# A change to a kernel

A Trainium2 kernel in raw Bass. Each change is traced through the code before it is run; then its result is given, and at the end why.

## The inputs

The reference program's inputs, by name, type and shape:

~~~text
x: float32 [64, 32, 512]
cond_128: float32 [64, 128]
fside_S_0: float32 [32]
L0_cond_W0: float32 [128, 128]
L0_cond_b0: float32 [128]
L0_cond_W1: float32 [128, 128]
L0_cond_b1: float32 [128]
L0_cond_W2: float32 [128, 8]
L0_cond_b2: float32 [8]
L0_cond_weight: float32 [8, 32, 32, 1]
L0_cond_bias_k: float32 [8, 32]
L0_attn_in_proj_w: float32 [10304, 512]
L0_attn_conv_weight: float32 [6144, 4]
L0_attn_conv_bias: float32 [6144]
L0_attn_dt_bias: float32 [64]
L0_attn_A_log: float32 [64]
L0_attn_D: float32 [64]
L0_attn_norm_weight: float32 [4096]
L0_attn_out_proj_w: float32 [512, 4096]
L0_cond2_weight: float32 [32, 8, 9]
L0_cond2_c_weight: float32 [32, 128]
L0_ffn_weight: float32 [512, 512]
L0_ffn_bias: float32 [512]
L0_ffn_centroids: float32 [64, 512]
L0_ffn_assignments: int32 [512]
~~~

## The kernel

This version passes the check below. Parts that the changes do not touch are left out, as marked.

~~~python
from contextlib import ExitStack
import concourse.bass as bass
from concourse import mybir
from concourse.alu_op_type import AluOpType as ALU
F32 = mybir.dt.float32
FR = mybir.dt.float32r
I32 = mybir.dt.int32
ACT = mybir.ActivationFunctionType
AX = mybir.AxisListType
NT = 16
NS = 32
XP = 520
RW = 3
RO = 2
C_ID, C_U, C_GM, C_WM, C_ONE, C_R, C_V, C_B4, C_T16, C_IOTA, C_END = 0, 128, 256, 384, 512, 640, 768, 800, 804, 820, 821
P_CW, P_CB, P_D, P_NW, P_B0, P_B1, P_DTB, P_AL, P_FS, P_END = 0, 192, 240, 272, 304, 305, 306, 307, 308, 309
ATANH = (0.3333333366025886, 0.19999853166420317, 0.14296178984803795, 0.10853288028800023, 0.11612164156967222)
GELU_IN = 128 + 128 + 64 + 8
class Queue:
    def __init__(self, book, step=1):
        self.items, self.book = [], book
    def wait(self, kind, key):
        self.items.append(("wait", kind, key))
    def op(self, fn, kind=None, key=None, step=1):
        if kind is not None:
            events = self.book.setdefault(kind, {})
            assert key not in events, (kind, key)
            events[key] = (len(events) + 1) * step
        self.items.append(("op", fn, kind, step))
    def emit(self, eng, sems):
        seen = {}
        for it in self.items:
            if it[0] == "wait":
                v = self.book[it[1]][it[2]]
                if seen.get(it[1], 0) < v:
                    eng.wait_ge(sems[it[1]], v)
                    seen[it[1]] = v
            else:
                ins = it[1](eng)
                if it[2] is not None:
                    ins.then_inc(sems[it[2]], it[3])
def adaln_attn_ffn_kernel(nc, x, emb, gin, b2, wbank, biask, w_in, w_dt, w_out, prm, cst, cw4, ctxw,
                          w_ffn, b_ffn, asg, x2s, out):
    ctx = ExitStack()
    with ctx:
        def sb(name, shape, dt=F32):
            return ctx.enter_context(nc.sbuf_tensor(name, shape, dt))
# ... lines 48 to 68 left out
        pb = sb("pb", [128, 576])
        xb = sb("xb", [64, 448], FR)
        cb = sb("cb", [128, 2, 512])
        big = sb("big", [128, 9216])
        xs = big[:, 0:2048].rearrange("p (j t) -> p j t", j=4)
        gate = big[:, 2048:4096].rearrange("p (j t) -> p j t", j=4)
        xsd = big[:, 4096:6144].rearrange("p (j t) -> p j t", j=4)
        Mb = big[:, 6144:7168].rearrange("p (b h q t) -> p b h q t", b=2, h=8, q=2)
        Bs = big[:, 8192:8704]
        Cs = big[:, 8704:9216]
        dtx = sb("dtx", [128, 2, 512])
        Lt = sb("Lt", [128, 1024])
        gmt = sb("gmt", [128, 2, 64])
        csel = sb("csel", [64, 128])[:, :]
        y = sb("y", [128, 2, 512])
        yq = sb("yq", [128, 512])
        yg = sb("yg", [128, 512])
        ysum = sb("ysum", [128, 256])
        yss = sb("yss", [128, 2, 128])
        vr = sb("vr", [128, 4])
        rs = sb("rs", [128, 4])
        mh = sb("mh", [128, 2])
        C = sb("C", [128, C_END])
        P = sb("P", [128, P_END])
        AW = sb("AW", [128, NT, 32])
# ... lines 94 to 103 left out
        PS = ctx.enter_context(nc.psum_tensor("PS", [128, 8, 512], F32))
        PP, PT, PG, PY, PO = (0, 1, 4), 2, 3, (5, 6), (7, 7, 5, 6)
        SEG = (7, 6)
# ... lines 107 to 111 left out
        abl2 = xb[:, 192:448].rearrange("p (b t) -> p b t", b=2)
        def bc(a, *shape):
            return a.to_broadcast(list(shape))
        sp.op(lambda e: e.dma_start(gin_t, gin), "ld_g", 0, 16)
# ... lines 116 to 133 left out
        def load_w(u, m):
            q = 10 * u + m
            if q >= RW:
                qq = q - RW
                sp.wait("w_lo", (qq // 10, qq % 10))
                sp.wait("w_hi", (qq // 10, qq % 10))
            sp.op(lambda e: e.dma_start(rw[:, q % RW, :], w_in[(10 * (u % 8) + m)]), f"ld_w{q % RW}", (u, m), 16)
        def load_o(u, j):
            q = 4 * u + j
            if q >= RO:
                qq = q - RO
                sp.wait("o_lo", (qq // 4, qq % 4))
                sp.wait("o_hi", (qq // 4, qq % 4))
            sp.op(lambda e: e.dma_start(ro[:, q % RO, :], w_out[4 * (u % 8) + j]), f"ld_o{q % RO}", (u, j), 16)
        def split_w_hi(u, m):
            q = 10 * u + m
            act.wait(f"ld_w{q % RW}", (u, m))
            if u >= 1:
                act.wait("proj", (2 * u - 1, m))
            act.op(lambda e: e.copy(wh[:, m, :], rw[:, q % RW, :]), "w_hi", (u, m))
        def split_w_lo(u, m):
            q = 10 * u + m
            pool.wait("w_hi", (u, m))
            pool.op(lambda e: e.tensor_tensor(wl[:, m, :], rw[:, q % RW, :], f(wh[:, m, :]), ALU.subtract), "w_lo", (u, m))
        def split_o_hi(u, j):
            q, c = 4 * u + j, P_NW + 4 * (u % 8) + j
            act.wait(f"ld_o{q % RO}", (u, j))
            if u >= 1:
                act.wait("O", (2 * u - 1, 3))
            act.op(lambda e: e.mul(oh[:, j, :], ro[:, q % RO, :], P[:, c:c + 1]), "o_hi", (u, j))
        def split_o_lo(u, j):
            q, c = 4 * u + j, P_NW + 4 * (u % 8) + j
            dve.wait("o_hi", (u, j))
            dve.op(lambda e: e.scalar_tensor_tensor(out=ol[:, j, :], in0=ro[:, q % RO, :], scalar=P[:, c:c + 1],
                                                    in1=f(oh[:, j, :]), op0=ALU.mult, op1=ALU.subtract), "o_lo", (u, j))
# ... lines 169 to 172 left out
        def keep_busy(times):
            pe.wait("ones", 0)
            for _ in range(times):
                pe.op(lambda e: e.matmul(PS[:, PP[0], :], yh[:, 0, 0:128], yh[:, 0, :], start=True, stop=True))
# ... lines 177 to 224 left out
        dve.op(lambda e: e.tensor_copy(big[:, 4096:4224], PS[:, PY[0], 0:128]), "mx", 0)
        dve.wait("mix", 1)
        dve.op(lambda e: e.tensor_copy(attT, PS[0:8, PY[1], 0:64]), "mx", 1)
        keep_busy(1)
        pe.wait("mx", 1)
        pe.op(lambda e: e.matmul(PS[0:64, PG, 64:96], attT, bkt, start=True, stop=True), "mix", 2)
        def mixing_weights_pool(c):
            pool.wait("mx", 0)
            pool.wait("ld_wb", 0)
            tmp = big[:, 1024 * c:1024 * c + 1024].rearrange("p (t o k) -> p t o k", t=4, o=32)
            pool.op(lambda e: e.tensor_tensor(
                tmp, bc(attr[:, 4 * c:4 * c + 4, :].rearrange("p t (o k) -> p t o k", o=1), 128, 4, 32, 8),
                bc(wb.rearrange("p (u o) k -> p u o k", u=1), 128, 4, 32, 8), ALU.mult), "mxp", (c, 8))
            for k in (4, 2, 1):
                dst = tmp[:, :, :, 0:k] if k > 1 else AW[:, 4 * c:4 * c + 4, :].rearrange("p t (o k) -> p t o k", k=1)
                pool.wait("mxp", (c, 2 * k))
                pool.op(lambda e, k=k, dst=dst: e.tensor_tensor(dst, tmp[:, :, :, 0:k], tmp[:, :, :, k:2 * k], ALU.add),
                        "mxp", (c, k))
        def mixing_weights_part(T, c):
            n = c - T
            attp = PS[:, PY[0], 0:128].rearrange("p (t k) -> p t k", t=16)
            tmp = big[:, 256 * T:256 * c].rearrange("p (t o k) -> p t o k", t=n, o=32)
            dve.op(lambda e: e.tensor_tensor(
                tmp, bc(attp[:, T:c, :].rearrange("p t (o k) -> p t o k", o=1), 128, n, 32, 8),
                bc(wb.rearrange("p (u o) k -> p u o k", u=1), 128, n, 32, 8), ALU.mult), "mxt", T)
            dve.wait("mxt", T)
            dve.op(lambda e: e.tensor_reduce(AW[:, T:c, :], tmp, AX.X, ALU.add), "awt", T)
        def bias_split():
            dve.wait("mix", 2)
            dve.op(lambda e: e.tensor_copy(agbh, PS[0:64, PG, 64:96]), "mx", 2)
            dve.wait("mx", 2)
            dve.op(lambda e: e.tensor_tensor(agbl, PS[0:64, PG, 64:96], f(agbh), ALU.subtract), "mx", 3)
        def context_pe():
            pe.wait("ld_cx", 0)
            pe.wait("mx", 0)
            pe.op(lambda e: e.matmul(PS[:, PG, 128:192], yq[:, 0:128], eT, start=True, stop=True), "cx", 0)
        def side_inputs():
            dve.wait("ld_c4", 0)
            dve.op(lambda e: e.tensor_tensor(w4[:, :, :].rearrange("p q o -> p (q o)"), y[:, 1, 0:96], C[:, C_WM:C_WM + 96],
                                             ALU.mult), "w4", 0)
            cxt = yq[:, 128:192].rearrange("p (t b) -> p t b", b=4)
            dve.wait("cx", 0)
            dve.op(lambda e: e.tensor_tensor(cxt, PS[:, PG, 128:192].rearrange("p (t b) -> p t b", b=4),
                                             bc(C[:, C_B4:C_B4 + 4].rearrange("p (o b) -> p o b", o=1), 128, 16, 4), ALU.mult),
                   "cxm", 0)
            dve.wait("cxm", 0)
            dve.op(lambda e: e.tensor_reduce(yq[:, 192:208], cxt, AX.X, ALU.add), "cxm", 1)
            dve.wait("cxm", 1)
            dve.op(lambda e: e.tensor_scalar(cxb[:, :], yq[:, 192:208], P[:, P_FS:P_FS + 1], None, ALU.add), "cxm", 2)
        def dt_weights():
            act.wait("ld_wd", 0)
            act.op(lambda e: e.copy(wdh[:, :], cb[:, 0, 0:256]), "wd", 0)
            dve.wait("wd", 0)
            dve.op(lambda e: e.tensor_tensor(wdl[:, :], cb[:, 0, 0:256], f(wdh[:, :]), ALU.subtract), "wdl", 0)
        def decay_rates():
            dve.wait("ld_p", 0)
            dve.op(lambda e: e.tensor_scalar(s4[:, 0:1], P[:, P_AL:P_AL + 1], 80.0, None, ALU.min), "al", 0)
            act.wait("al", 0)
            act.op(lambda e: e.activation(s4[:, 1:2], s4[:, 0:1], ACT.Exp), "rate", 0)
            dve.wait("rate", 0)
            dve.op(lambda e: e.tensor_scalar(scol[:, :], s4[:, 1:2], -1.0, None, ALU.mult), "al", 1)
        def X_bank(T):
            return (PT, PO[0], PY[1], PP[2], PY[0], PO[0], PY[1], PY[0])[T] if T < 8 else PT
        def X_dve(T):
# ... lines 289 to 292 left out
            dve.op(lambda e: e.tensor_tensor(
                bd.rearrange("p (b o) -> p b o", b=4), bc(AW[:, T:T + 1, :], 128, 4, 32),
                bc(C[:, C_B4:C_B4 + 4].rearrange("p (b o) -> p b o", o=1), 128, 4, 32), ALU.mult), "bd", T)
            dve.wait("mx", 3)
            for b, src, kind in ((abh2, agbh, "ab"), (abl2, agbl, "abl")):
                dve.op(lambda e, b=b, src=src: e.tensor_tensor(
# ... lines 299 to 317 left out
        def X_split(T, dst_h=None):
            a = 128 * (T % 8)
            src = PS[:, X_bank(T), :].rearrange("p (k t) -> p k t", k=4)
            act.wait("X", T)
            act.op(lambda e: e.copy(xh[:, :, a:a + 128], src), "xh", T)
            dve.wait("xh", T)
            dve.op(lambda e: e.tensor_tensor(xl[:, :, a:a + 128], src, f(xh[:, :, a:a + 128]), ALU.subtract), "xl", T)
        def D_bank(b):
            return PT
# ... lines 327 to 340 left out
        def D_chain(b):
            d, x = pb[:, 0:256], pb[:, 256:512]
            bias = P[0:64, P_DTB:P_DTB + 1]
            count = [0]
            def step(fn):
                if count[0]:
                    dve.wait("dch", (b, count[0] - 1))
                dve.op(fn, "dch", (b, count[0]))
                count[0] += 1
# ... lines 350 to 363 left out
            def add_two():
                dve.wait("de", b)
                step(lambda e: e.tensor_scalar(da[:, :], x, 2.0, None, ALU.add))
            def plus_max():
                dve.wait("dre", (b, 1))
                step(lambda e: e.scalar_tensor_tensor(out=dr[:, :], in0=dr[:, :], scalar=2.0, in1=d, op0=ALU.mult, op1=ALU.add))
            def last():
                dve.wait("al", 1)
                dve.wait("dch", (b, count[0] - 1))
                dve.op(lambda e: e.tensor_scalar(da[:, :], dr[:, :], scol[:, :], -120.0, ALU.mult, ALU.max), "dsp", b)
# ... lines 374 to 380 left out
            fns.append(lambda e: e.scalar_tensor_tensor(out=dr[:, :], in0=x, scalar=1.0, in1=da[:, :], op0=ALU.add, op1=ALU.mult))
            return [first, add_two] + [lambda fn=fn: step(fn) for fn in fns] + [plus_max, last]
        def DT_pe(b, free):
            pe.wait("dsp", b)
            for w in free:
                pe.wait(*w)
            for i, src in enumerate((dr[:, 0:128], dr[:, 128:256], da[:, 0:128], da[:, 128:256])):
                fn = lambda e, i=i, src=src: e.transpose(PS[:, SEG[0], 128 * i:128 * i + 128], src, ident)
                pe.op(fn, "DT", b) if i == 3 else pe.op(fn)
        def DT_split(b):
            a = 4 * (b % 2)
            turned = lambda t: t[:, a:a + 4, :].rearrange("p (r i) c -> p i r c", r=2)
            dt, av_ = (PS[:, SEG[0], k:k + 256].rearrange("p (i r c) -> p i r c", i=2, r=2) for k in (0, 256))
            act.wait("DT", b)
            act.op(lambda e: e.copy(turned(dtt), dt), "dtt", b)
            act.op(lambda e: e.copy(turned(ah), av_), "ah", b)
            dve.wait("ah", b)
            dve.op(lambda e: e.tensor_tensor(turned(al), av_, f(turned(ah)), ALU.subtract), "alo", b)
        shared = [("cxm", 0)]
        def who(n):
            return n // 16, (n % 16) // 2, n % 2
        def proj(n, m):
            half, g, tb = who(n)
            u, q, a = n // 2, 10 * n + m, 512 * (n % 2)
            pe.wait("w_hi", (u, m))
            pe.wait("w_lo", (u, m))
            pe.wait("xl", 4 * (2 * half + tb) + 3)
            if q >= 3:
                pn, pm_ = divmod(q - 3, 10)
                if pm_ < 6:
                    pe.wait("tap", (pn, pm_, 2))
                else:
                    pe.wait("ev", (pn, pm_))
            elif q == 2:
                pe.wait("xl", 3)
            bank = PP[q % 3]
            i = 0
            for k in range(4):
                for w, v in ((wh, xh), (wh, xl), (wl, xh)):
                    fn = lambda e, k=k, w=w, v=v, i=i: e.matmul(PS[:, bank, :], w[:, m, 128 * k:128 * k + 128],
                                                                v[:, k, a:a + 512], start=(i == 0), stop=(i == 11))
                    pe.op(fn, "proj", (n, m)) if i == 11 else pe.op(fn)
                    i += 1
        def evac(n, m):
# ... lines 425 to 428 left out
            if m < 6:
                z = 6 * n + m
                if z >= 2:
                    act.wait("silu", divmod(z - 2, 6))
                c = 6 * g + m
                if z == 0:
                    act.wait("mx", 1)
                    act.wait("wd", 0)
                    act.wait("mix", 2)
# ... lines 438 to 450 left out
            for i, d in enumerate((1, 2, 3)):
                w = P[:, P_CW + 4 * c + 3 - d:P_CW + 4 * c + 4 - d]
                dve.op(lambda e, d=d, w=w: e.scalar_tensor_tensor(out=cv[:, :, d:32], in0=pv[:, :, 0:32 - d], scalar=w,
                                                                  in1=cv[:, :, d:32], op0=ALU.mult, op1=ALU.add),
                       "tap", (n, m, i))
                if i < 2:
                    dve.wait("tap", (n, m, i))
        def silu(n, m):
            z = 6 * n + m
            act.wait("tap", (n, m, 2))
            if m < 2:
                if n >= 1:
                    act.wait("G", (n - 1, 3))
                dst = (Bs, Cs)[m]
            else:
                if n >= 1:
                    act.wait("T", (n - 1, 3))
                    act.wait("xsd", (n - 1, 3))
                else:
                    act.wait("mxp", (1, 1))
                dst = xs[:, m - 2, :]
            act.op(lambda e: e.activation(dst, cb[:, z % 2, :], ACT.Silu), "silu", (n, m))
        def xsd_op(n, j):
            half, g, tb = who(n)
            act.wait("silu", (n, 2 + j))
            act.wait(*(("y", (n - 1, 3)) if n >= 1 else ("mxp", (3, 1))))
            c = P_D + 4 * g + j
            act.op(lambda e: e.mul(xsd[:, j, :], xs[:, j, :], P[:, c:c + 1]), "xsd", (n, j))
        def av(n):
            half, g, tb = who(n)
            b = 2 * half + tb
            pool.wait("dtt", b)
            pool.wait("ah", b)
            pool.wait("alo", b)
            if n >= 1:
                pool.wait("O", (n - 1, 3))
            for src, dst, kind in ((ah, avh, "avh"), (al, avl, "avl")):
                pool.op(lambda e, src=src, dst=dst: e.tensor_tensor(
                    dst.rearrange("p (i h t) -> p i h t", i=4, h=8),
                    bc(f(src[:, 4 * tb:4 * tb + 4, 8 * g:8 * g + 8]).rearrange("p i (h o) -> p i h o", o=1), 128, 4, 8, 32),
                    bc(C[:, C_V:C_V + 32].rearrange("p (a b t) -> p a b t", a=1, b=1), 128, 4, 8, 32), ALU.mult), kind, n)
        def seg(n):
# ... lines 493 to 497 left out
            for r in range(2):
# ... lines 499 to 503 left out
                else:
                    pe.wait("xl", 5 + r)
                pe.op(lambda e, r=r: e.matmul(PS[:, SEG[r], :], uf[:, :], avh[:, 512 * r:512 * r + 512], start=True, stop=False))
                pe.op(lambda e, r=r: e.matmul(PS[:, SEG[r], :], uf[:, :], avl[:, 512 * r:512 * r + 512], start=False, stop=True),
                      "seg", (n, r))
        def expo(n):
            for r in range(2):
                act.wait("seg", (n, r))
                if n >= 1:
                    act.wait("M", (n - 1, 3))
                act.op(lambda e, r=r: e.activation(Lt[:, 512 * r:512 * r + 512], PS[:, SEG[r], :], ACT.Exp), "L", (n, r))
        def A(n, i):
            z, a = 4 * n + i, 128 * i
            if i == 0 and n in block_at:
                pe.wait("dre", (block_at[n], 1))
            for m in range(6):
                pe.wait("silu", (n, m))
            if z >= 1:
                pe.wait("dtx", divmod(z - 1, 4))
            if z == 0:
                pe.wait("alo", 0)
            for j in range(4):
                fn = lambda e, j=j: e.transpose(PS[:, PT, 128 * j:128 * j + 128], xs[:, j, a:a + 128], ident)
                pe.op(fn, "T", (n, i)) if j == 3 else pe.op(fn)
            pe.wait(*shared[0])
            shared[0] = ("Gm", (n, i))
            pe.op(lambda e: e.matmul(PS[:, PG, 128 * (i % 2):128 * (i % 2) + 128], Bs[:, a:a + 128], Cs[:, a:a + 128],
                                     start=True, stop=True), "G", (n, i))
        def A_dve(n, i):
            half, g, tb = who(n)
            z, r = 4 * n + i, i % 2
            dve.wait("T", (n, i))
            dve.wait("dtt", 2 * half + tb)
            if z >= 2:
                dve.wait("Y", divmod(z - 2, 4))
            dve.op(lambda e: e.tensor_tensor(
                dtx[:, r, :].rearrange("p (h c) -> p h c", h=8), PS[:, PT, :].rearrange("p (h c) -> p h c", h=8),
                bc(dtt[:, 4 * tb + i, 8 * g:8 * g + 8].rearrange("p (h o) -> p h o", o=1), 128, 8, 64), ALU.mult), "dtx", (n, i))
            dve.wait("G", (n, i))
            if z >= 2:
                dve.wait("M", divmod(z - 2, 4))
            for q in range(2):
                p, c = slice(64 * q, 64 * q + 64), 64 * q
                fn = lambda e, p=p, c=c: e.tensor_tensor(gmt[p, r, :], PS[p, PG, 128 * r + c:128 * r + c + 64],
                                                         C[p, C_GM + c:C_GM + c + 64], ALU.mult)
                dve.op(fn, "Gm", (n, i)) if q else dve.op(fn)
        def M_dve(n, i):
            r = i % 2
            if i >= 2 or n >= 1:
                dve.wait("Y", divmod(4 * n + i - 2, 4))
            dve.wait("L", (n, i // 2))
            dve.wait("Gm", (n, i))
            dve.op(lambda e: e.tensor_tensor(
                Mb[:, r], bc(Lt[:, 256 * i:256 * i + 256].rearrange("p (h o t) -> p h o t", h=8, o=1), 128, 8, 2, 32),
                bc(gmt[:, r, :].rearrange("p (o q t) -> p o q t", o=1, q=2), 128, 8, 2, 32), ALU.mult), "M", (n, i))
        def Y(n, i):
            z, r = 4 * n + i, i % 2
            pe.wait("M", (n, i))
            pe.wait("dtx", (n, i))
            if i == 2:
                pe.wait("y", (n, 1))
            if i == 0:
                pe.wait("L", (n, 1))
                if n >= 1:
                    pe.wait("acc", (n - 1, 3))
                else:
                    pe.wait("xl", 7)
            for h in range(8):
                for q in range(2):
                    c, p = 64 * (h % 2), slice(64 * q, 64 * q + 64)
                    fn = lambda e, h=h, q=q, c=c, p=p: e.matmul(
                        PS[c:c + 64, PY[q], 256 * r + 64 * (h // 2):256 * r + 64 * (h // 2) + 64],
                        dtx[p, r, 64 * h:64 * h + 64], Mb[p, r, h], start=True, stop=True)
                    pe.op(fn, "Y", (n, i)) if h == 7 and q else pe.op(fn)
        def y_dve(n, i):
            z, r, a = 4 * n + i, i % 2, 128 * i
            dve.wait("Y", (n, i | 1))
            for j in range(4):
                dve.wait("xsd", (n, j))
            if z == 0:
                dve.wait("cx", 0)
            if z == 1:
                dve.wait("w4", 0)
            if z >= 2:
                dve.wait("yq", divmod(z - 2, 4))
                dve.wait("yg", divmod(z - 2, 4))
            dve.op(lambda e: e.tensor_tensor(y[:, r, :].rearrange("p (j q t) -> p j q t", j=4, q=2),
                                             PS[:, PY[0]:PY[0] + 2, 256 * r:256 * r + 256].rearrange("p q (j t) -> p j q t", j=4),
                                             xsd[:, :, a:a + 128].rearrange("p j (q t) -> p j q t", q=2), ALU.add), "y", (n, i))
            dve.wait("y", (n, i))
            for m in range(6, 10):
                dve.wait("ev", (n, m))
            if z >= 1:
                dve.wait("yl", divmod(z - 1, 4))
            dve.op(lambda e: e.tensor_tensor(yg[:, :].rearrange("p (j t) -> p j t", j=4),
                                             y[:, r, :].rearrange("p (j t) -> p j t", j=4),
                                             gate[:, :, a:a + 128], ALU.mult), "yg", (n, i))
        def y_act(n, i):
            z, r = 4 * n + i, i % 2
            act.wait("y", (n, i))
            if z == 0:
                act.wait("cxm", 2)
            if z >= 1:
                act.wait("ys1", divmod(z - 1, 4))
            act.op(lambda e: e.activation(yq[:, :], y[:, r, :], ACT.Square), "yq", (n, i))
            act.wait("yg", (n, i))
            act.wait("seg", (n, 1))
            if z >= 2:
                act.wait("O", divmod(z - 2, 4))
            act.op(lambda e: e.copy(yh[:, r, :], yg[:, :]), "yh", (n, i))
        def y_pool(n, i):
            z, r = 4 * n + i, i % 2
            pool.wait("yq", (n, i))
            if z >= 1:
                pool.wait("ys2", divmod(z - 1, 4))
            pool.op(lambda e: e.tensor_tensor(ysum[:, :], yq[:, 0:256], yq[:, 256:512], ALU.add), "ys1", (n, i))
            pool.wait("ys1", (n, i))
            if z >= 2:
                pool.wait("S", divmod(z - 2, 4))
            pool.op(lambda e: e.tensor_tensor(yss[:, r, :], ysum[:, 0:128], ysum[:, 128:256], ALU.add), "ys2", (n, i))
            pool.wait("yh", (n, i))
            pool.op(lambda e: e.tensor_tensor(yl[:, r, :], yg[:, :], f(yh[:, r, :]), ALU.subtract), "yl", (n, i))
        def S(n, i):
            z, r = 4 * n + i, i % 2
            pe.wait("ys2", (n, i))
            pe.wait(*shared[0])
            shared[0] = ("var", (n, i))
            pe.op(lambda e: e.matmul(PS[:, PG, 256 + 128 * r:384 + 128 * r], yss[:, r, :], C[:, C_ONE:C_ONE + 128],
                                     start=True, stop=True), "S", (n, i))
        def rstd_dve(n, i):
            z, r = 4 * n + i, i % 2
            dve.wait("S", (n, i))
            if z >= 4:
                dve.wait("rs", divmod(z - 4, 4))
            dve.op(lambda e: e.tensor_scalar(vr[:, i:i + 1], PS[:, PG, 256 + 128 * r:257 + 128 * r], 1.0 / 512.0, 1e-5,
                                             ALU.mult, ALU.add), "var", (n, i))
        def rstd_pool(n, i):
            z = 4 * n + i
            pool.wait("var", (n, i))
            pool.wait("mh", 0)
            if z >= 4:
                pool.wait("acc", divmod(z - 4, 4))
            pool.op(lambda e: e.tensor_tensor(rs[:, i:i + 1], vr[:, i:i + 1], mh[:, 0:1], ALU.pow), "rs", (n, i))
        def O(n, i):
            z, r, u = 4 * n + i, i % 2, n // 2
            pe.wait("yh", (n, i))
            pe.wait("yl", (n, i))
            pe.wait("o_lo", (u, 3))
            if i == 0:
                pe.wait("L", (n, 0))
            elif i == 1:
                pe.wait("acc", (n, 0))
            else:
                pe.wait("y", (n, 3))
            q = 0
            for j in range(4):
                for v, w in ((yh, oh), (yh, ol), (yl, oh)):
                    fn = lambda e, j=j, v=v, w=w, q=q: e.matmul(PS[:, PO[i], :], v[:, r, 128 * j:128 * j + 128], w[:, j, :],
                                                                start=(q == 0), stop=(q == 11))
                    pe.op(fn, "O", (n, i)) if q == 11 else pe.op(fn)
                    q += 1
        def add_out(n, i):
            half, g, tb = who(n)
            T, r = 8 * half + 4 * tb + i, i % 2
            dve.wait("O", (n, i))
            dve.wait("rs", (n, i))
            dve.wait("X", T)
            if n >= 2 and g >= 1:
                dve.wait("acc", (n - 2, i))
            dve.op(lambda e: e.scalar_tensor_tensor(out=acc[:, T, 4:516], in0=PS[:, PO[i], :], scalar=rs[:, i:i + 1],
                                                    in1=acc[:, T, 4:516], op0=ALU.mult, op1=ALU.add), "acc", (n, i))
        dve.wait("ld_wb", 0)
        dve.wait("mx", 0)
        mixing_weights_part(0, 1)
        bias_split()
# ... lines 679 to 682 left out
        for T in range(4):
            X_pe(T, [("mx", 1)] if T else [("sx", 0)])
            keep_busy((4, 1, 1, 0)[T])
            if T == 0:
                X_split(0)
                X_dve(2)
                split_w_hi(0, 0)
            if T == 1:
                X_dve(3)
                dt_weights()
            if T >= 1:
                X_split(T)
                split_w_hi(0, T)
        context_pe()
        keep_busy(4)
        pool.wait("bd", 3)
        for T in range(4):
            split_w_lo(0, T)
        mixing_weights_pool(1)
        decay_rates()
        pace0 = (0, 4, 3, 3, 3, 0, 0, 1, 4, 4)
        pace = (0, 0, 1, 1, 3, 0, 0, 1, 4, 4)
        block_at = {0: 1, 15: 2, 16: 3}
        def X_tile(T, n):
            free = [{4: ("mx", 0), 5: ("xl", 1), 6: ("xl", 2), 7: ("xl", 4)}.get(T, ("xl", T - 1))]
            if n >= 1:
                free.append(("dtx", (n - 1, 3)))
            X_pe(T, free)
            X_split(T)
        chain = []
        def stage(n):
            real, prev = n < NS, n >= 1
            b = block_at.get(n)
            if n == 0:
                chain.extend(D_chain(0))
            for m in range(10 if real else 7):
                lag = 1
                if n == 0 and m == 1:
                    X_dve(4)
                    X_dve(5)
                if n + 1 in block_at and n >= 1 and m in (6, 7):
                    X_dve(4 * block_at[n + 1] + m - 6)
                if b is not None and m in (3, 4):
                    X_dve(4 * b + m - 1)
                if prev:
                    when = dict(O=(1, 3, 4, 5), rstd=(2, 4, 5, 6), acc=(2, 4, 5, 6)) if real else dict(O=(1, 2, 3, 4), rstd=(2, 3, 4, 5),
                                                                                                   acc=(2, 3, 4, 5))
                    at = lambda kind: [i for i in range(4) if when[kind][i] == m]
                    for i in at("rstd"):
                        rstd_dve(n - 1, i)
                        rstd_pool(n - 1, i)
                    for i in {0: (0,), 1: (1,), 3: (2, 3)}.get(m, ()):
                        y_dve(n - 1, i)
                        y_act(n - 1, i)
                        y_pool(n - 1, i)
                    if m <= 1:
                        A_dve(n - 1, m + 2)
                        M_dve(n - 1, m + 2)
                    for i in at("acc"):
                        add_out(n - 1, i)
                if real:
                    if m == 6:
                        av(n)
                        if n == 0:
                            side_inputs()
                    if m == 8:
                        A_dve(n, 0)
                    if m == 9:
                        M_dve(n, 0)
                        A_dve(n, 1)
                        M_dve(n, 1)
                for _ in range((pace0 if n == 0 else pace)[m]):
                    if chain:
                        chain.pop(0)()
                if real:
                    proj(n, m)
                    if n == 0 and m == 0:
                        D_pe(0, [("xl", 0)])
                    evac(n, m)
                    if n == 0 and m < 6:
                        split_w_hi(0, m + 4)
                        split_w_lo(0, m + 4)
                    if m < 6:
                        taps(n, m)
                    if 1 <= m <= 6:
                        silu(n, m - 1)
                    if m == 6:
                        xsd_op(n, 0)
                        xsd_op(n, 1)
                    if m in (7, 8):
                        xsd_op(n, m - 5)
                    if n % 2 == 0 and 5 <= m <= 8:
                        split_o_hi(n // 2, m - 5)
                    if n % 2 == 0 and m >= 6:
                        split_o_lo(n // 2, m - 6)
                    if n % 2 == 1 and n < NS - 1:
                        split_w_hi(n // 2 + 1, m)
                        split_w_lo(n // 2 + 1, m)
                if n == 0 and m in (2, 3):
                    mixing_weights_pool(m)
                if n == 0 and m == 5:
                    DT_pe(0, [("xl", 5)])
                    DT_split(0)
                if n - 1 in block_at and m == 5:
                    assert not chain
                    DT_pe(block_at[n - 1], [("acc", (n - 1, 1))])
                    DT_split(block_at[n - 1])
                if b is not None:
                    if 1 <= m - lag <= 4:
                        X_tile(4 * b + m - 1 - lag, n)
                    if m == 6:
                        D_pe(b, [("xl", 4 * b + 3)])
                        chain.extend(D_chain(b))
                if prev:
                    if m == 2:
                        Y(n - 1, 2)
                        Y(n - 1, 3)
                    for i in at("O"):
                        O(n - 1, i)
                        S(n - 1, i)
                if real:
                    if m == 7:
                        seg(n)
                        expo(n)
                    if m >= 7:
                        A(n, m - 7)
                    if m == 9:
                        Y(n, 0)
                        Y(n, 1)
                if prev and m == 0:
                    A(n - 1, 3)
                if n == NS:
# ... lines 815 to 821 left out
        def last_acc(T):
            return ("acc", (16 * (T // 8) + 14 + (T // 4) % 2, T % 4))
        def store_x2(T):
            sp.wait(*last_acc(T))
            sp.wait("pad", 1)
            sp.op(lambda e: e.dma_start(x2s[T], acc[:, T, :]), f"sx{T // 4}", T, 16)
        def G_of(T):
            w = (wh, wl)[(T % 4) // 2][:, :, :].rearrange("p a b -> p (a b)").bitcast(F32)
            return w[:, 2068 * (T % 2):2068 * (T % 2) + 2068].rearrange("p (b c) -> p b c", b=4)
        def load_G(T):
            sp.wait(f"sx{T // 4}", 4 * (T // 4) + 3)
            if T < 4:
                sp.wait("proj", (end_n, 4 if T % 2 == 0 else 8))
            else:
                sp.wait("cv", T - 4)
            for j in range(4):
                src = bass.AP(x2s.tensor, T * 128 * XP + j, [[XP, 32], [32 * XP, 4], [1, 517]])
                sp.op(lambda e, j=j, src=src: e.dma_start(G_of(T)[32 * j:32 * j + 32], src), f"ld_G{T % 4}", (T, j), 16)
# ... lines 840 to 848 left out
        LATE, APART = 10, 2
        def x3_slot(high, T):
            if T < LATE:
                return (xhf if high else xlf)[:, 2304 + 512 * (T % 3):2816 + 512 * (T % 3)]
            if T < LATE + 4:
                return (oh if high else ol)[:, T - LATE, :]
            return (yh if high else yl)[:, T - LATE - 4, :]
# ... lines 856 to 877 left out
        sp.op(lambda e: e.dma_start(raws[3], w_ffn[3]), "ld_f3", 0, 16)
        sp.wait("silu", (end_n, 5))
        sp.op(lambda e: e.dma_start(bB, b_ffn), "ld_bf", 0, 16)
        sp.wait("T", (end_n, 3))
# ... lines 882 to 886 left out
        def weights2(k):
            act.wait(f"ld_f{k}", 0)
            act.wait("proj", (end_n, 9))
            act.op(lambda e: e.copy(fh[:, k, :], raws[k]), "fh", k)
            pool.wait("fh", k)
            pool.op(lambda e: e.tensor_tensor(fl[:, k, :], raws[k], f(fh[:, k, :]), ALU.subtract), "fl", k)
        def one_hot():
            dve.wait("ld_as", 0)
            dve.op(lambda e: e.tensor_copy(asf, asi), "oh0", 0)
            dve.wait("oh0", 0)
            dve.wait("M", (end_n, 3))
            dve.op(lambda e: e.tensor_scalar(ohf, asf, C[0:64, C_IOTA:C_IOTA + 1], None, ALU.is_equal), "oh1", 0)
            dve.op(lambda e: e.memset(pmx[:, :], 0.0), "pm", -1)
        spots = [big[:, 2048 + 512 * T:2560 + 512 * T] for T in range(14)] + [dtx[:, 0, :], dtx[:, 1, :]]
        qs = sb("qs", [128, NT])
        def conv2(T):
# ... lines 903 to 908 left out
            G = G_of(T)
# ... lines 910 to 914 left out
        def x3_act(T):
            act.wait("cv", T)
            if T >= 2:
                act.wait("xt", T - 2)
            else:
                act.wait("T", (end_n, 3))
            act.op(lambda e: e.activation(xs[:, T % 2, :], PS[:, PP[T % 2], :], ACT.Identity, bias=cxb[:, T:T + 1]), "x3", T)
        def turn(T):
            pe.wait("x3", T)
            if T >= 1:
                pe.wait("x3l", T - 1)
            else:
                pe.wait("dtx", (end_n, 3))
            for k in range(4):
                fn = lambda e, k=k: e.transpose(PS[:, PT, 128 * k:128 * k + 128], xs[:, T % 2, 128 * k:128 * k + 128], ident)
                pe.op(fn, "xt", T) if k == 3 else pe.op(fn)
        def x3_split(T):
            act.wait("xt", T)
            if T >= LATE:
                act.wait("O", (end_n, 3))
            elif T >= 3:
                act.wait("ff", (T - 3, 0))
            act.op(lambda e: e.copy(x3_slot(True, T), PS[:, PT, :]), "x3h", T)
            dve.wait("x3h", T)
            dve.op(lambda e: e.tensor_tensor(x3_slot(False, T), PS[:, PT, :], f(x3_slot(True, T)), ALU.subtract), "x3l", T)
        FB = ((SEG[0], PP[2]), PY)
        def ffn_bank(T, c):
            if c == 0 and T >= LATE + 2:
                return (PP[0], PP[1], FB[0][1], FB[1][1])[T - LATE - 2]
            return FB[T % 2][c]
# ... lines 945 to 964 left out
        def dense(T, c):
            a, b = ((0, 288), (288, 512))[c]
            dve.wait("ff", (T, c))
            if T == 0:
                dve.wait("yh", (end_n, 3))
                dve.wait("Y", (end_n, 3))
            if c == 1:
                dve.wait("se", T)
            dve.op(lambda e: e.tensor_tensor(spots[T][:, a:b], PS[:, ffn_bank(T, c), 0:b - a], bB[:, a:b], ALU.add), "dn", (T, c))
        def ffn_ops(T):
# ... lines 975 to 980 left out
            if T >= 1:
                dve.wait("fn", T - 1)
                dve.wait("q", T - 1)
            dve.op(lambda e: e.tensor_reduce(s4[:, 0:1], lgt, AX.X, ALU.max), "fm", T)
            dve.wait("fm", T)
            dve.op(lambda e: e.tensor_scalar(nm, s4[:, 0:1], -10.0, None, ALU.mult), "fn", T)
            act.wait("fn", T)
            if T >= 2:
                act.wait("pm", T - 2)
# ... lines 990 to 1050 left out
        def stored(T, kind):
            last_store[0] = T
            sp.wait(kind, T)
            sp.op(lambda e: e.dma_start(out[T], acc[:, T, 4:516]), "st", T, 16)
        def finish(T):
            dve.wait("rsel", 0)
            dve.wait("res", T)
            dve.wait(f"sx{T // 4}", 4 * (T // 4) + 3)
            dve.op(lambda e: e.copy_predicated(acc[:, T, 4:516], rsel.bitcast(I32), spots[T]), "fin", T)
            stored(T, "fin")
        def finish_late(T):
            d = spots[T]
            dense(T, 0)
            dve.wait("rsel", 0)
            dve.wait("dn", (T, 0))
            dve.op(lambda e: e.scalar_tensor_tensor(out=d, in0=d, scalar=qs[:, T:T + 1], in1=rsel, op0=ALU.mult, op1=ALU.mult), "sel", T)
            pool.wait("sel", T)
            pool.wait(f"sx{T // 4}", 4 * (T // 4) + 3)
            pool.op(lambda e: e.tensor_tensor(acc[:, T, 4:516], acc[:, T, 4:516], d, ALU.add), "add", T)
            stored(T, "add")
        def finish_apart(T):
            d = spots[T]
            pool.wait("rows", 0)
            pool.wait("res", T)
            pool.wait(f"sx{T // 4}", 4 * (T // 4) + 3)
            pool.op(lambda e: e.tensor_tensor(d, d, rows, ALU.mult), "sel2", T)
            pool.wait("sel2", T)
            pool.op(lambda e: e.tensor_tensor(acc[:, T, 4:516], acc[:, T, 4:516], d, ALU.add), "add", T)
            stored(T, "add")
# ... lines 1080 to 1094 left out
        sems = {k: ctx.enter_context(nc.semaphore("s_" + k)) for k in book}
# ... lines 1096 to 1101 left out
def kernel(x, cond_128, fside_S_0, L0_cond_W0, L0_cond_b0, L0_cond_W1, L0_cond_b1, L0_cond_W2, L0_cond_b2,
# ... lines 1103 to 1108 left out
    A = np.asarray
# ... lines 1110 to 1113 left out
    b2 = np.tile(A(L0_cond_b2)[None, :], (64, 1))
    wbank = np.tile(A(L0_cond_weight)[..., 0].transpose(2, 1, 0).reshape(32, 256), (4, 1))
    wi = A(L0_attn_in_proj_w)
    def lay(rows):
        return wi[rows].T.reshape(4, 128, 128).transpose(1, 0, 2).reshape(128, 512)
    rows = []
    for g in range(8):
        rows += [8192 + 128 * g, 9216 + 128 * g] + [4096 + 512 * g + 128 * j for j in range(4)] + [512 * g + 128 * j for j in range(4)]
    w_in = np.stack([lay(slice(r, r + 128)) for r in rows])
    w_dt = wi[10240:10304].T.reshape(4, 128, 64).transpose(1, 0, 2).reshape(128, 256)
    w_out = A(L0_attn_out_proj_w).T.reshape(32, 128, 512)
    cw, cb = A(L0_attn_conv_weight), A(L0_attn_conv_bias)
    cc = []
    for g in range(8):
        cc += [4096 + 128 * g, 5120 + 128 * g] + [512 * g + 128 * j for j in range(4)]
    cwp = np.stack([cw[c:c + 128] for c in cc], axis=1).reshape(128, 192)
    cbp = np.stack([cb[c:c + 128] for c in cc], axis=1)
    Dp = np.repeat(A(L0_attn_D), 64).reshape(32, 128).T
    nw = A(L0_attn_norm_weight).reshape(32, 128).T
    dtb = np.tile(A(L0_attn_dt_bias), 2)[:, None]
    alog = np.tile(A(L0_attn_A_log), 2)[:, None]
    prm = cat([cwp, cbp, Dp, nw, A(L0_cond_b0)[:, None], A(L0_cond_b1)[:, None], dtb, alog, np.tile(A(fside_S_0), 4)[:, None]], axis=1)
    p = np.arange(128)
    s = p % 32
    seq = p // 32
    same = seq[:, None] == seq[None, :]
    cst = np.zeros((128, C_END), np.float32)
    cst[:, C_ID:C_ID + 128] = np.eye(128)
    cst[:, C_U:C_U + 128] = same & (p[:, None] > p[None, :])
    cst[:, C_GM:C_GM + 128] = same & (p[None, :] >= p[:, None])
    m4 = (s[:, None] // 8) == (np.arange(32)[None, :] // 8)
    cst[:, C_WM:C_WM + 96] = cat([m4, m4, m4 & (seq[:, None] == 3)], axis=1)
    cst[:, C_ONE:C_ONE + 128] = 1.0
    b = np.arange(64)
    cst[:64, C_R:C_R + 128] = (b[:, None] % 4) == seq[None, :]
    cst[:, C_V:C_V + 32] = s[:, None] <= np.arange(32)[None, :]
    cst[:, C_B4:C_B4 + 4] = seq[:, None] == np.arange(4)[None, :]
    cst[:64, C_T16:C_T16 + 16] = (b[:, None] // 4) == np.arange(16)[None, :]
    cst[:, C_IOTA] = p
    w2 = A(L0_cond2_weight)
    wt = np.tile(w2.transpose(1, 2, 0), (4, 1, 1))
    cw4 = np.concatenate([np.stack([wt[:, j], wt[:, 4 + j], wt[:, 8]], axis=1) for j in range(4)]).reshape(128, 96)
    ctxw = np.tile(A(L0_cond2_c_weight).T, (1, 4))
    w_ffn = cat([A(L0_ffn_weight).T, A(L0_ffn_centroids).T], axis=1).reshape(4, 128, 576)
    b_ffn = np.tile(cat([A(L0_ffn_bias), np.zeros(64, np.float32)])[None, :], (128, 1))
    asg = np.tile(A(L0_ffn_assignments)[None, :], (64, 1))
    arrays = dict(x=xa, emb=embT, gin=gin, b2=b2, wbank=wbank, biask=A(L0_cond_bias_k), w_in=w_in, w_dt=w_dt, w_out=w_out,
                  prm=prm, cst=cst, cw4=cw4, ctxw=ctxw, w_ffn=w_ffn, b_ffn=b_ffn, asg=asg)
    nc = bacc.Bacc("TRN2", target_bir_lowering=False, num_devices=1, dynamic_dma_scratch_size=1024)
    maps, args = {}, []
    for name, a in arrays.items():
        a = np.ascontiguousarray(a)
        maps[f"in_{name}"] = a
        args.append(nc.dram_tensor(f"in_{name}", a.shape, mybir.dt.from_np(a.dtype), kind="ExternalInput").ap())
    o = nc.dram_tensor("out_x", (16, 128, 512), F32, kind="ExternalOutput").ap()
    x2s = nc.dram_tensor("x2s", (16, 128, XP), F32, kind="Internal").ap()
# ... lines 1170 to 1173 left out
~~~

## The check

Each version is built for the chip and then run in the instruction-level simulator with its race detector on. The run must end, and the outputs must be finite and agree with the reference within bounds. A version can fail by a data race, a semaphore race, a deadlock, NaN or inf, wrong values, a read of memory that it has not written, or a refusal by the build. The simulator fills memory that was never written with NaN and refuses most reads of bytes that still belong to an earlier tile.

## Change 1, to the kernel above

~~~diff
--- before.py
+++ after.py
@@ -78,7 +78,7 @@
         Cs = big[:, 8704:9216]
         dtx = sb("dtx", [128, 2, 512])
         Lt = sb("Lt", [128, 1024])
-        gmt = sb("gmt", [128, 2, 64])
+        gmt = sb("gmt", [128, 4, 64])
         csel = sb("csel", [64, 128])[:, :]
         y = sb("y", [128, 2, 512])
         yq = sb("yq", [128, 512])
@@ -256,7 +256,8 @@
             dve.op(lambda e: e.tensor_tensor(agbl, PS[0:64, PG, 64:96], f(agbh), ALU.subtract), "mx", 3)
         def context_pe():
             pe.wait("ld_cx", 0)
-            pe.wait("mx", 0)
+            pe.wait(*shared[0])
+            shared[0] = ("cxm", 0)
             pe.op(lambda e: e.matmul(PS[:, PG, 128:192], yq[:, 0:128], eT, start=True, stop=True), "cx", 0)
         def side_inputs():
             dve.wait("ld_c4", 0)
@@ -396,7 +397,7 @@
             act.op(lambda e: e.copy(turned(ah), av_), "ah", b)
             dve.wait("ah", b)
             dve.op(lambda e: e.tensor_tensor(turned(al), av_, f(turned(ah)), ALU.subtract), "alo", b)
-        shared = [("cxm", 0)]
+        shared = [("mx", 3)]
         def who(n):
             return n // 16, (n % 16) // 2, n % 2
         def proj(n, m):
@@ -460,7 +461,7 @@
             act.wait("tap", (n, m, 2))
             if m < 2:
                 if n >= 1:
-                    act.wait("G", (n - 1, 3))
+                    act.wait("G", n - 1)
                 dst = (Bs, Cs)[m]
             else:
                 if n >= 1:
@@ -525,10 +526,25 @@
             for j in range(4):
                 fn = lambda e, j=j: e.transpose(PS[:, PT, 128 * j:128 * j + 128], xs[:, j, a:a + 128], ident)
                 pe.op(fn, "T", (n, i)) if j == 3 else pe.op(fn)
+        def G_all(n):
+            pe.wait("silu", (n, 0))
+            pe.wait("silu", (n, 1))
             pe.wait(*shared[0])
-            shared[0] = ("Gm", (n, i))
-            pe.op(lambda e: e.matmul(PS[:, PG, 128 * (i % 2):128 * (i % 2) + 128], Bs[:, a:a + 128], Cs[:, a:a + 128],
-                                     start=True, stop=True), "G", (n, i))
+            shared[0] = ("Gm", n)
+            for i in range(4):
+                for q in range(4):
+                    a = 128 * i + 32 * q
+                    fn = lambda e, i=i, q=q, a=a: e.matmul(PS[32 * q:32 * q + 32, PG, 32 * i:32 * i + 32], Bs[:, a:a + 32],
+                                                           Cs[:, a:a + 32], start=True, stop=True)
+                    pe.op(fn, "G", n) if i == 3 and q == 3 else pe.op(fn)
+        def G_mask(n):
+            dve.wait("G", n)
+            if n >= 1:
+                dve.wait("M", (n - 1, 3))
+            dve.op(lambda e: e.tensor_tensor(
+                gmt[:, :, :].rearrange("p i (q t) -> p i q t", q=2),
+                bc(PS[:, PG, 0:128].rearrange("p (i o t) -> p i o t", i=4, o=1), 128, 4, 2, 32),
+                bc(C[:, C_GM:C_GM + 64].rearrange("p (o q t) -> p o q t", o=1, q=2), 128, 4, 2, 32), ALU.mult), "Gm", n)
         def A_dve(n, i):
             half, g, tb = who(n)
             z, r = 4 * n + i, i % 2
@@ -539,23 +555,15 @@
             dve.op(lambda e: e.tensor_tensor(
                 dtx[:, r, :].rearrange("p (h c) -> p h c", h=8), PS[:, PT, :].rearrange("p (h c) -> p h c", h=8),
                 bc(dtt[:, 4 * tb + i, 8 * g:8 * g + 8].rearrange("p (h o) -> p h o", o=1), 128, 8, 64), ALU.mult), "dtx", (n, i))
-            dve.wait("G", (n, i))
-            if z >= 2:
-                dve.wait("M", divmod(z - 2, 4))
-            for q in range(2):
-                p, c = slice(64 * q, 64 * q + 64), 64 * q
-                fn = lambda e, p=p, c=c: e.tensor_tensor(gmt[p, r, :], PS[p, PG, 128 * r + c:128 * r + c + 64],
-                                                         C[p, C_GM + c:C_GM + c + 64], ALU.mult)
-                dve.op(fn, "Gm", (n, i)) if q else dve.op(fn)
         def M_dve(n, i):
             r = i % 2
             if i >= 2 or n >= 1:
                 dve.wait("Y", divmod(4 * n + i - 2, 4))
             dve.wait("L", (n, i // 2))
-            dve.wait("Gm", (n, i))
+            dve.wait("Gm", n)
             dve.op(lambda e: e.tensor_tensor(
                 Mb[:, r], bc(Lt[:, 256 * i:256 * i + 256].rearrange("p (h o t) -> p h o t", h=8, o=1), 128, 8, 2, 32),
-                bc(gmt[:, r, :].rearrange("p (o q t) -> p o q t", o=1, q=2), 128, 8, 2, 32), ALU.mult), "M", (n, i))
+                bc(gmt[:, i, :].rearrange("p (o q t) -> p o q t", o=1, q=2), 128, 8, 2, 32), ALU.mult), "M", (n, i))
         def Y(n, i):
             z, r = 4 * n + i, i % 2
             pe.wait("M", (n, i))
@@ -693,7 +701,6 @@
             if T >= 1:
                 X_split(T)
                 split_w_hi(0, T)
-        context_pe()
         keep_busy(4)
         pool.wait("bd", 3)
         for T in range(4):
@@ -732,6 +739,8 @@
                         rstd_dve(n - 1, i)
                         rstd_pool(n - 1, i)
                     for i in {0: (0,), 1: (1,), 3: (2, 3)}.get(m, ()):
+                        if i == 2 and real:
+                            G_mask(n)
                         y_dve(n - 1, i)
                         y_act(n - 1, i)
                         y_pool(n - 1, i)
@@ -741,6 +750,8 @@
                     for i in at("acc"):
                         add_out(n - 1, i)
                 if real:
+                    if m == 3 and not prev:
+                        G_mask(n)
                     if m == 6:
                         av(n)
                         if n == 0:
@@ -797,6 +808,11 @@
                     if m == 2:
                         Y(n - 1, 2)
                         Y(n - 1, 3)
+                if real and m == 2:
+                    G_all(n)
+                if n == 0 and m == 5:
+                    context_pe()
+                if prev:
                     for i in at("O"):
                         O(n - 1, i)
                         S(n - 1, i)
@@ -1140,7 +1156,8 @@
     cst = np.zeros((128, C_END), np.float32)
     cst[:, C_ID:C_ID + 128] = np.eye(128)
     cst[:, C_U:C_U + 128] = same & (p[:, None] > p[None, :])
-    cst[:, C_GM:C_GM + 128] = same & (p[None, :] >= p[:, None])
+    t = np.arange(64)
+    cst[:, C_GM:C_GM + 64] = (t[None, :] // 32 == seq[:, None] % 2) & (t[None, :] % 32 >= s[:, None])
     m4 = (s[:, None] // 8) == (np.arange(32)[None, :] // 8)
     cst[:, C_WM:C_WM + 96] = cat([m4, m4, m4 & (seq[:, None] == 3)], axis=1)
     cst[:, C_ONE:C_ONE + 128] = 1.0
~~~

### Trace

1. Hunks in order.
   - `gmt` grows from [128,2,64] to [128,4,64], which is 512 B more per partition.
   - `context_pe` now waits on `shared[0]` and sets it to `("cxm", 0)`. It writes bank PG (3), columns 128:192.
   - `shared` starts at `("mx", 3)`.
   - `silu` for m<2 waits `("G", n - 1)`.
   - The G matmul leaves `A`. `G_all(n)` issues 16 matmuls into `PS[32q:32q+32, PG, 32i:32i+32]`, and `G_mask(n)` writes all of `gmt`.
   - `A_dve` loses its G wait, M wait and masking. `M_dve` waits `("Gm", n)` and reads `gmt[:, i, :]`.
   - `context_pe()` moves from the prologue to stage 0, m=5. `G_all` runs at m=2 and `G_mask` at m=3.
   - The `C_GM` constant becomes 64 columns wide.

2. Values. For partition p=32q+s, block i, the matmul gives PG[p, 32i+t] = sum over k of Bs[k, 128i+32q+s]·Cs[k, 128i+32q+t]. That is the diagonal 32×32 block of the old 128×128 product. Old `gmt` kept, for a partition half, 64 columns (two sequences) under `same & (t >= p)`. The new mask is `(t // 32 == seq % 2) & (t % 32 >= s)`. Take p=70: seq 2, s=6, so the kept columns are t=6..31. The old mask at p=70 used columns 64..127 with column>=70, seq 2, giving local 6..31. Take p=127: seq 3, s=31, new column 63; old global column 127, local 63. They are equal. `Y` contracts partitions 64q..64q+63 of `Mb[p, r, h]` over [2,32] columns, so the layout still matches.

3. Mask operand shapes. The output is `p i (q t)`, [128,4,2,32]. The PSUM input is [128,4,1,32] broadcast on the third dim, and C is [128,1,2,32] broadcast on the second. Three free dims each, one PSUM input, fp32 output to SBUF. `C` columns 64:128 of the mask field are zero from `np.zeros`, and no printed line still reads them.

4. Is the matmul legal? The stationary operand is [128,32], the moving one [128,32], the output 32 partitions starting at 0, 32, 64 or 96. The Trainium skill's TensorE page puts the column tile at the output's start partition, with 0/32/64/96 allowed. Rows span all 128, so there are no different row tiles in one bank. Each matmul is `start=True, stop=True`; a later one in the same quadrant clears bits and not data, as the PSUM page states, so block i=0 survives i=3. All 128 partitions by 128 columns are written before `G_mask` reads 0:128. A refusal of start partition 96 by the builder cannot be excluded from the printed lines, but no stated rule supports it.

5. PG ownership, stage 0. `mix` 2 writes PG 64:96; `mx` 2 and `mx` 3 read it. `G_all(0)` waits `("mx", 3)` and overwrites 0:128 afterwards. It sets `("Gm", 0)`. `context_pe` at m=5 waits that, so VectorE has finished reading the bank. It sets `("cxm", 0)`, the increment of the op that reads 128:192. `S(0,0)` at stage 1, m=1 waits it. No overlap of TensorE write and VectorE read is left.

6. PG ownership, stage 1. `S(0,0)` sets `("var", (0,0))`, and `rstd_dve(0,0)` at m=2 reads it. `G_all(1)` at m=2 waits that var and sets `("Gm", 1)`. `G_mask(1)` is at m=3. `S(0,1)` at m=3 waits Gm 1; m=4 and m=5 wait var (0,1) and (0,2). Stage 2's `S(1,0)` waits var (0,3). In stage 32, `real` is false, no G_all is issued, and S runs at m=1..4 on the var chain alone. Every handover is covered.

7. Is the moved context read stale? Its operands are `yq[:, 0:128]` and `eT`. `yq` is first overwritten by `y_act(0,0)`, which waits `("cxm", 2)`. The allocation of `eT` is left out. The only printed consumer-side guard of the matmul is in `y_dve`: `if z == 0: dve.wait("cx", 0)`, before writing `y[:, 0]`, beside `w4` guarding `y[:, 1]`. This suggests that `eT` sits in `y[:, 0]`, untouched until then. If it sat in `cb` or `pb` instead, evac or D_chain would now precede the read; the printed lines give no sign of this beyond evac's waits on `mx` 1 and `mix` 2. This point stays slightly open.

8. Deadlock at stage 0, m=5..6? `context_pe` is behind `DT_pe(0)`, which waits `dsp` 0, and `side_inputs` on VectorE waits `cx`. Could the chain still owe `last` after m=6? `DT_split(0)`, emitted at m=5, already makes VectorE wait `ah` 0, which needs DT 0. A chain still unfinished there would have hung the passing version. Hence `dsp` 0 is already queued before it, and `cx` can complete.

9. Deadlock in steady state, n=5. `G_mask(5)` (VectorE, m=3) needs G 5, which needs silu (5,0) and (5,1), emitted on ScalarE at m=1 and m=2. These need taps (5,0) and (5,1), on VectorE at m=0 and m=1. PE before `G_all(5)` holds proj (5,2) and Y(4,2), Y(4,3), needing M (4,3) from m=1 and y (4,1) from m=1. Every dependence points to an earlier emission. For n=0, G_mask at m=3 needs taps of m=0,1 and `mx` 3; X_tile(4) at m=2 needs X_dve(4) from m=1. n=31 behaves as n=5. No cycle appears.

10. Buffer reuse. Is `gmt` overwritten while M reads it? `G_mask(n)` waits `("M", (n - 1, 3))`. The four slots make per-tile waits unnecessary, and M(n,i) waits Gm n. `Bs`/`Cs`: silu (n,0), (n,1) wait G n-1, whose increment sits on matmul i=3,q=3. TensorE matmuls complete in program order, so that one stands for all 16. At n=31 the regions are later `spots` 12 and 13, and `dense(0)` waits Y (31,3), issued after G on the same queue.

11. Removed waits. `A(n,i)` lost only the PG handover; PT is still guarded by `dtx`. `A_dve` retains T, dtt and Y(z-2) for `dtx`. Semaphore keys for G and Gm are unique integers now. Whether a left-out line still names a tuple key of G or Gm, or views `gmt` in its old layout, cannot be seen; no printed line does. The space total cannot be formed, and growth is small.

12. Weighing. No printed line leads to a fault. The riskiest new access is the delayed `context_pe`, reading `eT` and writing PG between Gm 0 and S(0,0). It is closed by `pe.wait(*shared[0])` for the bank and, as far as shown, `dve.wait("cx", 0)` for the operand. Residual doubt lies in the location of `eT` and in the column tile at partition 96. The forecast is a pass.

Verdict before the run: it passes the check (chance of passing: 77 in 100).

### Result

The version passed the check. It also gave the right result on a Trainium2 chip.

## Why change 1 passed

A near version deadlocked:

~~~text
DeadlockException: Deadlock detected!
simulate(): machine quiescent with 59 timeline(s) still parked — deadlock:
  core 0 I-1050: parked on SemWait { wait: SyncWait { sync_type: semaphore, id: 182, ant_name: Some("s_cxm"), wait_mode: sem_ge_imm, wait_value: Some(1), wait_reg: None }, receive_overhead_ns: 29 }
  core 0 I-12564: parked on SemWait { wait: SyncWait { sync_type: semaphore, id: 162, ant_name: Some("s_proj"), wait_mode: sem_ge_imm, wait_value: Some(4), wait_reg: None }, receive_overhead_ns: 4 }
[cut]
~~~

From that version to this one:

~~~diff
--- before.py
+++ after.py
@@ -257,5 +257,6 @@
         def context_pe():
             pe.wait("ld_cx", 0)
-            pe.wait("mx", 0)
+            pe.wait(*shared[0])
+            shared[0] = ("cxm", 0)
             pe.op(lambda e: e.matmul(PS[:, PG, 128:192], yq[:, 0:128], eT, start=True, stop=True), "cx", 0)
         def side_inputs():
@@ -397,5 +398,5 @@
             dve.wait("ah", b)
             dve.op(lambda e: e.tensor_tensor(turned(al), av_, f(turned(ah)), ALU.subtract), "alo", b)
-        shared = [("cxm", 0)]
+        shared = [("mx", 3)]
         def who(n):
             return n // 16, (n % 16) // 2, n % 2
@@ -701,5 +702,4 @@
                 X_split(T)
                 split_w_hi(0, T)
-        context_pe()
         keep_busy(4)
         pool.wait("bd", 3)
@@ -811,4 +811,6 @@
                 if real and m == 2:
                     G_all(n)
+                if n == 0 and m == 5:
+                    context_pe()
                 if prev:
                     for i in at("O"):
~~~

The riskiest place is the first handover of bank PG in stage 0. In the near version `shared = [("cxm", 0)]`, so `G_all(0)`, emitted at m=2, makes TensorE wait for `cxm` 0. `side_inputs` raises that on VectorE only at m=6, behind `G_mask(0)` at m=3, whose `dve.wait("G", n)` needs `G_all(0)`. That is a cycle.

The message fits. I-1050 is parked on `s_cxm` at value 1, likely TensorE before the first G matmul. I-12564 waits for `s_proj` 4, which is `proj(0, 3)`, queued behind it; the waiting engine is not named.

The kernel before the change also started from `cxm` 0, but its first such wait was in `A(0, 0)` at m=7, after `side_inputs`, and nothing on VectorE before m=6 needed G.

Now `shared = [("mx", 3)]` names an event of `bias_split`, which precedes the stages and ends the last read of PG 64:96. `context_pe` moves to m=5, waits for `("Gm", 0)` and passes on `("cxm", 0)`, which `S(0, 0)` waits for in stage 1, after `side_inputs`. The order comes from the code. The need to keep TensorE writes and VectorE reads of one bank and quadrant apart comes from the Trainium skill's PSUM page.

The trace in hindsight. Step 5 decided it, with step 8 for the moved `context_pe` and step 9 for `G_mask(0)`; the trace did not spell out the cycle that an initial `cxm` would make. Step 7 is false in "The only printed consumer-side guard of the matmul is in `y_dve`": `side_inputs` also has `dve.wait("cx", 0)`, and `y_act` waits for `("cxm", 2)`, which follows it. Its "`yq` is first overwritten by `y_act(0,0)`" holds only for the operand's columns 0:128: `side_inputs` writes `yq` 128:208 earlier. Step 7's place for `eT` was a guess from left-out lines; the passing run shows that the moved read still gets the right data, not where `eT` lies. Step 8 rests on `D_chain`, partly left out, and infers its length from the passing kernel. The build and the chip run settle the doubt about output partition 96 and step 11's doubt about stale G or Gm keys.

To carry over. When a change moves the first user of a handed-over PSUM bank earlier, check that the chain's initial event is raised before that point on its own engine's queue, and not behind an instruction that waits for the new user.
